# A change to a kernel

A Trainium2 kernel in raw Bass. Each change is traced through the code before it is run; then its result is given, and at the end why.

## The inputs

From the reference program:

~~~python
kernel_name = 'mk_dlrm_tower_d1_rec_r8_83f2f5'
~~~

The reference program's inputs, by name, type and shape:

~~~text
dense_ctx: float32 [1024, 16]
ids: int32 [1024, 39]
tbl_0: float32 [1000, 16]
tbl_1: float32 [12500, 16]
tbl_2: float32 [1250, 16]
tbl_3: float32 [125000, 16]
tbl_4: float32 [12500, 16]
tbl_5: float32 [1250, 16]
tbl_6: float32 [1250, 16]
tbl_7: float32 [125000, 16]
tbl_8: float32 [1000, 16]
tbl_9: float32 [1000, 16]
tbl_10: float32 [12500, 16]
tbl_11: float32 [1000, 16]
tbl_12: float32 [1250, 16]
tbl_13: float32 [1000, 16]
tbl_14: float32 [125000, 16]
tbl_15: float32 [1250, 16]
tbl_16: float32 [125000, 16]
tbl_17: float32 [125000, 16]
tbl_18: float32 [1250, 16]
tbl_19: float32 [125000, 16]
tbl_20: float32 [1250, 16]
tbl_21: float32 [1250, 16]
tbl_22: float32 [1250, 16]
tbl_23: float32 [12500, 16]
tbl_24: float32 [125000, 16]
tbl_25: float32 [125000, 16]
tbl_26: float32 [1250, 16]
tbl_27: float32 [1250, 16]
tbl_28: float32 [12500, 16]
tbl_29: float32 [12500, 16]
tbl_30: float32 [1000, 16]
tbl_31: float32 [125000, 16]
tbl_32: float32 [12500, 16]
tbl_33: float32 [1000, 16]
tbl_34: float32 [1250, 16]
tbl_35: float32 [12500, 16]
tbl_36: float32 [1250, 16]
tbl_37: float32 [1250, 16]
tbl_38: float32 [125000, 16]
W_top1: float32 [272, 512]
b_top1: float32 [512]
W_top2: float32 [512, 256]
b_top2: float32 [256]
W_top3: float32 [256, 1]
L0_rec_W0: float32 [1521, 128]
L0_rec_W1: float32 [2496, 128]
L0_rec_W2: float32 [2496, 128]
L0_rec_b0: float32 [128]
L0_rec_b1: float32 [128]
L0_rec_b2: float32 [128]
~~~

## The kernel

This version passes the check below.

~~~python
from contextlib import ExitStack
import concourse.bass as bass
from concourse import mybir
F32 = mybir.dt.float32
F32R = mybir.dt.float32r
I32 = mybir.dt.int32
U32 = mybir.dt.uint32
ALU = mybir.AluOpType
ACT = mybir.ActivationFunctionType
P = 128
B, F, D = 1024, 39, 16
L, H = 128, 64
DENSE = 16
COLS = B * D
CH = 512
QS = 4
BC = CH // D
TB = 32
FL = P // TB
MO = TB // D
MI = -(-F // (FL * MO))
GATHERS = MI * MO
CHUNKS = COLS // CH
BLOCKS = CHUNKS // QS
SHIFTS = (F + 1) // 2
SPT = P // F
P0 = SPT * F
T0 = -(-SHIFTS // SPT)
T1 = -(-F // 2)
XROWS = F + SPT * T0
LT = 4
LOADS = T1 // LT
M1, M2 = 512, 256
NAT, SPLIT, POOL = range(3)
LAG = 1
EARLY = 1
RING = (4, 4, 2)
class Job:
    def __init__(self, layer, t0, n, kind):
        self.layer, self.t0, self.n, self.kind = layer, t0, n, kind
        self.split = kind == SPLIT
        self.parts = P0 if layer == 0 else P
GROUPS = {0: "N2 S2 N2 N1",
          1: "N2 S2 N2 S2 N2 S2 N2 S2 N2 P2",
          2: "N2 S2 N2 S2 N2 S2 S2 N2 S2 P2"}
SLOT = [max(int(g[1]) for v in GROUPS.values() for g in v.split() if g[0] == k) for k in "NSP"]
def layer_jobs(layer):
    jobs, t = [], 0
    for g in GROUPS[layer].split():
        jobs.append(Job(layer, t, int(g[1]), "NSP".index(g[0])))
        t += jobs[-1].n
    assert t == (T0 if layer == 0 else T1)
    return jobs
def plan():
    first, chunk = layer_jobs(0), layer_jobs(1) + layer_jobs(0) + layer_jobs(2)
    per = []
    for kind in (NAT, SPLIT, POOL):
        n = 0
        for j in first:
            if j.kind == kind:
                j.n_before = n
                n += 1
        start = n
        for j in chunk:
            if j.kind == kind:
                j.n_before = n
                n += 1
        per.append(n - start)
        assert per[kind] * QS % RING[kind] == 0
    return first, chunk, per
def cin_tower(nc, ids, bases, table, dense_t, w_top1, b_top1, w_top2, b_top2, w_top3,
              w0a, w0b, w1, w2, b0, b1, b2, out):
    first_jobs, chunk_jobs, PER = plan()
    n1, n0 = len(layer_jobs(1)), len(layer_jobs(0))
    jobs1, jobs0, jobs2 = chunk_jobs[:n1], chunk_jobs[n1:n1 + n0], chunk_jobs[n1 + n0:]
    x_dram = nc.dram_tensor("x_rows", (XROWS, COLS), F32, kind="Internal").ap()
    with ExitStack() as ctx:
        def sb(name, shape, dt=F32):
            return ctx.enter_context(nc.sbuf_tensor(name, shape, dt))
        def pb(name):
            return ctx.enter_context(nc.psum_tensor(name, [P, CH], F32))
        def sem(name):
            return ctx.enter_context(nc.semaphore(name))
        ids_all = sb("ids_all", [P, CHUNKS, GATHERS], I32)
        bases_sb = sb("bases_sb", [P, GATHERS], I32)
        rows_all = sb("rows_all", [P, CHUNKS, GATHERS], I32)
        rows_now = sb("rows_now", [P, GATHERS], I32)
        emb = sb("emb", [P, GATHERS * D])
        x_t = sb("x_t", [P, MI * TB])
        x_self = sb("x_self", [P, CH])
        x_shift = sb("x_shift", [P, T0, CH])
        x_pair = sb("x_pair", [P, T1, CH])
        kinds = (NAT, SPLIT, POOL)
        z = [[sb(f"z{k}_{i}", [P, SLOT[k], CH]) for i in range(RING[k])] for k in kinds]
        z_hi = [sb(f"z_hi{i}", [P, SLOT[SPLIT], CH], F32R) for i in range(RING[SPLIT])]
        z_lo = [sb(f"z_lo{i}", [P, SLOT[SPLIT], CH], F32R) for i in range(RING[SPLIT])]
        r01 = sb("r01", [P, CH])
        r2 = sb("r2", [P, CH])
        fold = sb("fold", [P, CH])
        sum01 = sb("sum01", [P, B])
        sum2 = sb("sum2", [P, B])
        dense = sb("dense", [DENSE, B])
        bias = [sb(f"bias{i}", [P, 1]) for i in range(3)]
        all_jobs = layer_jobs(0) + layer_jobs(1) + layer_jobs(2)
        w_at, s_at, n_nat, n_split = {}, {}, 0, 0
        for j in all_jobs:
            if j.split:
                s_at[j.layer, j.t0] = n_split
                n_split += j.n
            else:
                w_at[j.layer, j.t0] = n_nat
                n_nat += j.n
        w_nat = sb("w_nat", [P, n_nat, L])
        w_hi = sb("w_hi", [P, n_split, L], F32R)
        w_lo = sb("w_lo", [P, n_split, L], F32R)
        stage = x_pair[:].rearrange("p t (a l) -> p (t a) l", l=L)
        w0_a, w0_b = stage[0:P0, 0:T0, :], stage[0:P0, T0:2 * T0, :]
        w_raw = stage[:, 2 * T0:2 * T0 + n_split, :]
        def w_dst(j):
            return w_raw[:, s_at[j.layer, j.t0]:][:, 0:j.n, :] if j.split else w_nat[:, w_at[j.layer, j.t0]:][:, 0:j.n, :]
        wt1 = x_shift[:, 0:3, :]
        wt2 = x_shift[:, 3:5, :].rearrange("p a (k n) -> p (a k) n", n=M2)
        y_sb = x_shift[0:1, 5:7, :].rearrange("p a n -> p (a n)")
        wt3 = x_self[:, 0:M2 // P]
        bt1 = x_self[:, 8:8 + M1 // P]
        bt2 = x_self[:, 16:16 + M2 // P]
        hid1 = [x_pair[:, 0:4, :], x_pair[:, 4:8, :]]
        hid2 = z[SPLIT]
        h1, h2 = sb("h1", [P, CH]), sb("h2", [P, CH])
        ps = [pb("ps_layer0"), pb("ps_layer1"), pb("ps_layer2")]
        ps_m = [pb(f"ps_m{i}") for i in range(4)]
        ids_in = sem("ids_in")
        small_in = sem("small_in")
        w0_in = sem("w0_in")
        w_in = sem("w_in")
        w0_made = sem("w0_made")
        pads_zero = sem("pads_zero")
        w_hi_made = sem("w_hi_made")
        w_split_made = sem("w_split_made")
        rows_made = sem("rows_made")
        rows_copied = sem("rows_copied")
        emb_in = sem("emb_in")
        t_made = sem("t_made")
        x_stored = sem("x_stored")
        x_self_in = sem("x_self_in")
        x_pair_in = [sem(f"x_pair_in{g}") for g in range(LOADS)]
        z_made = [sem(f"z_made{k}") for k in kinds]
        hi_made = sem("hi_made")
        lo_made = sem("lo_made")
        z_used = [sem(f"z_used{k}") for k in kinds]
        h_made = [sem("h1_made"), sem("h2_made")]
        ps0_free = sem("ps0_free")
        r01_made = sem("r01_made")
        r01_used = sem("r01_used")
        r2_made = sem("r2_made")
        r2_used = sem("r2_used")
        folded = sem("folded")
        top_in = sem("top_in")
        ps_m_made = sem("ps_m_made")
        ps_m_read = sem("ps_m_read")
        out_stored = sem("out_stored")
        ps_free = [ps0_free, r01_made, r2_made]
        passed = {nc.sync: sem("sp_passed"), nc.gpsimd: sem("pool_passed"), nc.tensor: sem("pe_passed")}
        TOP = M1 // P + M2 // P + 1
        W_DMAS = n1 + len(jobs2) + 2
        X_STORE = 16 * (-(-F // MI) - (-(XROWS - F) // MI))
        def place(job, c):
            absent = job.layer == 2 and type(c) is int and c == CHUNKS - 1
            return job.n_before - absent * sum(j.kind == job.kind for j in jobs0)
        def count(job, c):
            return place(job, c) + 1 if c is None else c * PER[job.kind] + place(job, c) + 1
        def ring(job, c, q):
            return (place(job, c) + (0 if c is None else q * PER[job.kind])) % RING[job.kind]
        def wait_made(eng, job, c):
            wait_apart(eng, z_made[job.kind], count(job, c))
        def wait_used(eng, job, c):
            eng.wait_ge(z_used[job.kind], count(job, c) + RING[job.kind])
        def wait_apart(eng, s, value):
            eng.wait_ge(s, value)
            eng.sem_inc(passed[eng], 1)
        def blocks(eng, body):
            with eng.Fori(0, BLOCKS - 1) as i:
                body(i, False)
            body(BLOCKS - 1, True)
        def x_cols(row0, dims, c):
            return bass.AP(x_dram.tensor, c * CH + row0 * COLS,
                           [[s * COLS, n] for s, n in dims] + [[1, CH]])
        block = ctx.enter_context(nc.Block())
        @block.sync
        def _(sp):
            sp.dma_start(ids_all[:], ids).then_inc(ids_in, 16)
            sp.dma_start(bases_sb[:], bases).then_inc(ids_in, 16)
            sp.dma_start(w0_a, w0a).then_inc(w0_in, 16)
            sp.dma_start(w0_b, w0b).then_inc(w0_in, 16)
            for w, jobs in ((w1, layer_jobs(1)), (w2, layer_jobs(2))):
                for j in jobs:
                    full = min(j.n, F // 2 - j.t0)
                    sp.dma_start(w_dst(j)[:, 0:full, :], w[j.t0 * P:(j.t0 + full) * P, :].rearrange(
                        "(t p) l -> p t l", p=P)).then_inc(w_in, 16)
                sp.dma_start(w_dst(j)[0:H, full, :], w[(T1 - 1) * P:F * H, :]).then_inc(w_in, 16)
            for i, b in enumerate((b0, b1, b2)):
                sp.dma_start(bias[i][:], b.rearrange("(p o) -> p o", o=1)).then_inc(small_in, 16)
            sp.dma_start(dense[:], dense_t).then_inc(small_in, 16)
            def store_x(c):
                wait_apart(sp, t_made, c + 1)
                for first, end in ((0, F), (F, XROWS)):
                    for u in range(FL * MO):
                        n = min(MI, end - first - u * MI)
                        if n > 0:
                            dst = bass.AP(x_dram.tensor, c * CH + (first + u * MI) * COLS,
                                          [[BC, D], [COLS, n], [1, BC]])
                            sp.dma_start(dst, x_t[u * D:(u + 1) * D, 0:n * BC].rearrange(
                                "d (f b) -> d f b", b=BC)).then_inc(x_stored, 16)
            def load_shift(c):
                for j in range(SPT):
                    rows = slice(j * F, (j + 1) * F)
                    sp.dma_start(x_self[rows], x_cols(0, [[1, F]], c)).then_inc(x_self_in, 16)
                    sp.dma_start(x_shift[rows], x_cols(j, [[1, F], [SPT, T0]], c)).then_inc(x_self_in, 16)
            def load_pair(g, c):
                t = g * LT
                for odd in range(2):
                    sp.dma_start(x_pair[odd * H:(odd + 1) * H, t:t + LT, :],
                                 x_cols(2 * t + odd, [[0, H], [2, LT]], c)).then_inc(x_pair_in[g], 16)
            def load_top():
                for k in range(2):
                    sp.dma_start(wt1[:, k, :], w_top1[k * P:(k + 1) * P, :]).then_inc(top_in, 16)
                sp.dma_start(wt1[0:DENSE, 2, :], w_top1[2 * P:, :]).then_inc(top_in, 16)
                sp.dma_start(wt2, w_top2.rearrange("(k p) n -> p k n", p=P)).then_inc(top_in, 16)
                sp.dma_start(wt3, w_top3).then_inc(top_in, 16)
                sp.dma_start(bt1, b_top1).then_inc(top_in, 16)
                sp.dma_start(bt2, b_top2).then_inc(top_in, 16)
            store_x(0)
            sp.wait_ge(x_stored, X_STORE)
            load_shift(0)
            sp.wait_ge(w_split_made, 1)
            for g in range(LOADS):
                load_pair(g, 0)
            store_x(1)
            for j in first_jobs:
                wait_made(sp, j, None)
            def body(i, last):
                for q in range(QS):
                    c = i * QS + q
                    if last and q == QS - 1:
                        load_top()
                        break
                    wait_apart(sp, x_stored, X_STORE * (c + 2))
                    load_shift(c + 1)
                    loaded = 0
                    for n, j in enumerate(jobs2):
                        wait_made(sp, j, c)
                        if n == 0:
                            for j0 in jobs0:
                                wait_made(sp, j0, c)
                            if not (last and q == QS - 2):
                                store_x(c + 2)
                        while loaded < LOADS and (loaded + 1) * LT <= j.t0 + j.n:
                            load_pair(loaded, c + 1)
                            loaded += 1
            blocks(sp, body)
            sp.wait_ge(ps_m_read, 2 * TOP)
            sp.dma_start(out.rearrange("b o -> o b"), y_sb).then_inc(out_stored, 16)
            sp.wait_ge(out_stored, 16)
        @block.gpsimd
        def _(pool):
            pool.sem_inc(r01_used, 1)
            pool.sem_inc(r2_used, 1)
            pool.wait_ge(ids_in, 32)
            nc.gpsimd.tensor_tensor(rows_all[:], ids_all[:],
                                    bases_sb[:].rearrange("p (o m) -> p o m", o=1).broadcast_to([P, CHUNKS, GATHERS]),
                                    ALU.add).then_inc(rows_made, 1)
            pool.wait_ge(rows_made, 1)
            def gather(c):
                if not (type(c) is int and c == 0):
                    wait_apart(pool, t_made, c)
                nc.gpsimd.tensor_copy(rows_now[:], rows_all[:, bass.ds(c, 1), :].rearrange(
                    "p o m -> p (o m)")).then_inc(rows_copied, 1)
                wait_apart(pool, rows_copied, c + 1)
                for m in range(GATHERS):
                    nc.gpsimd.indirect_dma_start(
                        out=emb[:, m * D:(m + 1) * D], out_offset=None, in_=table,
                        in_offset=bass.IndirectOffsetOnAxis(ap=rows_now[:, m:m + 1].bitcast(U32), axis=0),
                    ).then_inc(emb_in, 16)
            for c in range(3):
                gather(c)
            def pool_products(jobs, c, q, h):
                for j in jobs:
                    if j.kind == POOL:
                        wait_apart(pool, h_made[j.layer - 1], c + 1)
                        for load in range(j.t0 // LT, -(-(j.t0 + j.n) // LT)):
                            wait_apart(pool, x_pair_in[load], 32 * (c + 1))
                        wait_apart(pool, z_used[POOL], count(j, c))
                        nc.gpsimd.tensor_tensor(
                            z[POOL][ring(j, c, q)][:, 0:j.n, :], x_pair[:, j.t0:j.t0 + j.n, :],
                            h[:].rearrange("p (o n) -> p o n", o=1).broadcast_to([P, j.n, CH]),
                            ALU.mult).then_inc(z_made[POOL], 1)
            def sum_dims(which, total, r, made, used, c):
                wait_apart(pool, made, c + 2)
                n, level = CH // 2, 0
                nc.gpsimd.tensor_tensor(fold[:, 0:n], r[:, 0:n], r[:, n:2 * n], ALU.add).then_inc(used, 1)
                wait_apart(pool, used, c + 2)
                at = 0
                while n > 2 * BC:
                    n //= 2
                    nc.gpsimd.tensor_tensor(fold[:, at + 2 * n:at + 3 * n], fold[:, at:at + n],
                                            fold[:, at + n:at + 2 * n], ALU.add).then_inc(folded, 1)
                    at, level = at + 2 * n, level + 1
                    wait_apart(pool, folded, c * 6 + which * 3 + level)
                nc.gpsimd.tensor_tensor(total[:, bass.ds(c * BC, BC)], fold[:, at:at + BC],
                                        fold[:, at + BC:at + 2 * BC], ALU.add).then_inc(folded, 1)
                wait_apart(pool, folded, c * 6 + which * 3 + 3)
            def body(i, last):
                for q in range(QS):
                    c = i * QS + q
                    pool_products(jobs1, c, q, h1)
                    sum_dims(0, sum01, r01, r01_made, r01_used, c)
                    if not (last and q + 3 >= QS):
                        gather(c + 3)
                    pool_products(jobs2, c, q, h2)
                    sum_dims(1, sum2, r2, r2_made, r2_used, c)
            blocks(pool, body)
        @block.scalar
        def _(act):
            for free in ps_free:
                act.sem_inc(free, 1)
            act.wait_ge(w0_made, 2)
            act.wait_ge(w_in, W_DMAS * 16)
            nc.scalar.activation(w_hi[:], w_raw, ACT.Copy).then_inc(w_hi_made, 1)
            act.wait_ge(small_in, 64)
            def split_hi(job, c, q):
                if job.split:
                    n, kind = count(job, c), job.kind
                    act.wait_ge(z_made[kind], n)
                    act.wait_ge(z_used[kind], n)
                    k = ring(job, c, q)
                    nc.scalar.activation(z_hi[k][0:job.parts, 0:job.n, :], z[kind][k][0:job.parts, 0:job.n, :],
                                         ACT.Copy).then_inc(hi_made, 1)
            def relu_h(layer, h, last_job, c):
                wait_used(act, last_job, c)
                nc.scalar.activation(h[0:H, :], ps[layer][0:H, :], ACT.Relu, bias=bias[layer][0:H, :])
                nc.scalar.activation(h[H:P, :], ps[layer][0:H, :], ACT.Relu,
                                     bias=bias[layer][0:H, :]).then_inc(h_made[layer], 1)
            def relu_direct0(c):
                act.wait_ge(r01_used, c + 1)
                nc.scalar.activation(r01[0:H, :], ps[0][H:P, :], ACT.Relu,
                                     bias=bias[0][H:P, :]).then_inc(ps_free[0], 1)
            def relu2(c):
                wait_used(act, jobs2[-1], c)
                act.wait_ge(r2_used, c + 1)
                nc.scalar.activation(r2[:], ps[2][:], ACT.Relu, bias=bias[2][:]).then_inc(r2_made, 1)
            last_split = [j for j in jobs2 if j.split][-1]
            assert last_split.t0 >= M1 // P
            def relu_top(n, to, bias_m, m):
                act.wait_ge(ps_m_made, n + 1)
                nc.scalar.activation(to, ps_m[n % 4][:], ACT.Relu, bias=bias_m[:, m:m + 1]).then_inc(ps_m_read, 1)
            early = [j for j in jobs1 if j.split][:EARLY]
            for j in first_jobs:
                split_hi(j, None, 0)
            relu_h(0, h1, first_jobs[-1], None)
            for j in early:
                split_hi(j, 0, 0)
            def body(i, last):
                for q in range(QS):
                    c = i * QS + q
                    end = last and q == QS - 1
                    relu_direct0(c)
                    for j in jobs1:
                        if j not in early:
                            split_hi(j, c, q)
                    if not end:
                        for j in jobs0:
                            split_hi(j, c, q)
                    relu_h(1, h2, jobs1[-1], c)
                    nc.scalar.activation(r01[H:P, :], ps[1][H:P, :], ACT.Relu,
                                         bias=bias[1][H:P, :]).then_inc(r01_made, 1)
                    for g, j in enumerate(jobs2):
                        split_hi(j, c, q)
                        if j is last_split and end:
                            act.wait_ge(top_in, 7 * 16)
                            for m in range(M1 // P):
                                relu_top(m, hid1[0][:, m, :], bt1, m)
                        if g == len(jobs2) // 2 and not end:
                            relu_h(0, h1, jobs0[-1], c)
                    if not end:
                        for j in early:
                            split_hi(j, c + 1, q + 1)
                    relu2(c)
            blocks(act, body)
            for half_b in range(2):
                n = half_b * TOP
                if half_b:
                    for m in range(M1 // P):
                        relu_top(n + m, hid1[1][:, m, :], bt1, m)
                for m in range(M2 // P):
                    relu_top(n + M1 // P + m, hid2[half_b][:, m, :], bt2, m)
                act.wait_ge(ps_m_made, n + TOP)
                nc.scalar.activation(y_sb[:, half_b * CH:(half_b + 1) * CH], ps_m[(n + TOP - 1) % 4][0:1, :],
                                     ACT.Copy).then_inc(ps_m_read, 1)
        @block.vector
        def _(dve):
            dve.sem_inc(lo_made, RING[SPLIT])
            nc.vector.memset(w_dst(jobs1[-1])[H:P, jobs1[-1].n - 1, :], 0.0)
            pads = nc.vector.memset(w_dst(jobs2[-1])[H:P, jobs2[-1].n - 1, :], 0.0)
            for j in first_jobs:
                if j.split:
                    pads = nc.vector.memset(w_dst(j)[96:P], 0.0)
            pads.then_inc(pads_zero, 1)
            dve.wait_ge(pads_zero, 1)
            dve.wait_ge(w0_in, 32)
            for j in first_jobs:
                w0_sum = nc.vector.tensor_tensor(w_dst(j)[0:P0], w0_a[:, j.t0:j.t0 + j.n, :],
                                                 w0_b[:, j.t0:j.t0 + j.n, :], ALU.add)
            w0_sum.then_inc(w0_made, 2)
            def split_w_lo():
                dve.wait_ge(w_hi_made, 1)
                nc.vector.tensor_tensor(w_lo[:], w_raw, w_hi[:].bitcast(F32),
                                        ALU.subtract).then_inc(w_split_made, 1)
            def product(job, c, q, x, h):
                n, k = count(job, c), ring(job, c, q)
                if job.split:
                    dve.wait_ge(lo_made, n)
                else:
                    dve.wait_ge(z_used[NAT], n)
                rows = job.parts
                nc.vector.tensor_tensor(z[job.kind][k][0:rows, 0:job.n, :], x,
                                        h.rearrange("p (o n) -> p o n", o=1).broadcast_to([rows, job.n, CH]),
                                        ALU.mult).then_inc(z_made[job.kind], 1)
            def split_lo(job, c, q):
                dve.wait_ge(hi_made, count(job, c))
                k, rows = ring(job, c, q), job.parts
                nc.vector.tensor_tensor(z_lo[k][0:rows, 0:job.n, :], z[SPLIT][k][0:rows, 0:job.n, :],
                                        z_hi[k][0:rows, 0:job.n, :].bitcast(F32),
                                        ALU.subtract).then_inc(lo_made, 1)
            def layer(jobs, c, q, h, wait_x):
                pending = []
                for g, j in enumerate(jobs):
                    if j.kind == POOL:
                        continue
                    wait_x(g)
                    x = x_shift[0:P0, j.t0:j.t0 + j.n, :] if j.layer == 0 else x_pair[:, j.t0:j.t0 + j.n, :]
                    product(j, c, q, x, h)
                    if j.kind == SPLIT:
                        pending.append((g, j))
                    if pending and pending[0][0] <= g - LAG:
                        split_lo(pending.pop(0)[1], c, q)
                for _, j in pending:
                    split_lo(j, c, q)
            def layer0(jobs, c, q, chunk):
                def wait_x(g):
                    if g == 0:
                        dve.wait_ge(x_self_in, 2 * SPT * 16 * (chunk + 1))
                layer(jobs, c, q, x_self[0:P0], wait_x)
            def transpose_x(c):
                dve.wait_ge(emb_in, 16 * GATHERS * (c + 1))
                if not (type(c) is int and c == 0):
                    dve.wait_ge(x_stored, X_STORE * c)
                nc.vector.transpose(x_t[:], emb[:]).then_inc(t_made, 1)
            transpose_x(0)
            split_w_lo()
            transpose_x(1)
            layer0(first_jobs, None, 0, 0)
            def body(i, last):
                for q in range(QS):
                    c = i * QS + q
                    dve.wait_ge(h_made[0], c + 1)
                    def wait_pair(g):
                        j = jobs1[g]
                        for load in range(-(-j.t0 // LT), -(-(j.t0 + j.n) // LT)):
                            dve.wait_ge(x_pair_in[load], 32 * (c + 1))
                    layer(jobs1, c, q, h1[:], wait_pair)
                    if not (last and q == QS - 1):
                        layer0(jobs0, c, q, c + 1)
                    if not (last and q >= QS - 2):
                        transpose_x(c + 2)
                    dve.wait_ge(h_made[1], c + 1)
                    layer(jobs2, c, q, h2[:], lambda g: None)
            blocks(dve, body)
        @block.tensor
        def _(pe):
            for k in kinds:
                pe.sem_inc(z_used[k], RING[k])
            def contract(jobs, c, q, bank, free):
                pe.wait_ge(ps_free[bank], free)
                for j in jobs:
                    n, k, rows = count(j, c), ring(j, c, q), j.parts
                    if j.split:
                        pe.wait_ge(lo_made, n + RING[j.kind])
                        s = s_at[j.layer, j.t0]
                        passes = ((w_hi, s, z_hi[k]), (w_lo, s, z_hi[k]), (w_hi, s, z_lo[k]))
                    else:
                        pe.wait_ge(z_made[j.kind], n)
                        passes = ((w_nat, w_at[j.layer, j.t0], z[j.kind][k]),)
                    for t in range(j.n):
                        for p, (w, at, v) in enumerate(passes):
                            mm = nc.tensor.matmul(
                                ps[bank][:], w[0:rows, at + t, :], v[0:rows, t, :],
                                start=j is jobs[0] and t == 0 and p == 0,
                                stop=j is jobs[-1] and t == j.n - 1 and p == len(passes) - 1)
                    mm.then_inc(z_used[j.kind], 1)
            pe.wait_ge(w0_made, 2)
            pe.wait_ge(w_split_made, 1)
            contract(first_jobs, None, 0, 0, 1)
            pe.wait_ge(w_in, W_DMAS * 16)
            def top(n, terms, first=True, last=True):
                if first and n >= 4:
                    pe.wait_ge(ps_m_read, n - 3)
                for k, (w, v) in enumerate(terms):
                    mm = nc.tensor.matmul(ps_m[n % 4][0:w.shape[-1], :], w, v, start=first and k == 0,
                                          stop=last and k == len(terms) - 1)
                if last:
                    mm.then_inc(ps_m_made, 1)
            def maps01(half_b, m):
                cols = slice(half_b * CH, (half_b + 1) * CH)
                return [(wt1[0:DENSE, 2, m * P:(m + 1) * P], dense[:, cols]), (wt1[:, 0, m * P:(m + 1) * P], sum01[:, cols])]
            def maps2(half_b, m):
                return [(wt1[:, 1, m * P:(m + 1) * P], sum2[:, half_b * CH:(half_b + 1) * CH])]
            def hidden2_y(half_b):
                n = half_b * TOP + M1 // P
                pe.wait_ge(ps_m_read, n)
                for m in range(M2 // P):
                    top(n + m, [(wt2[:, k, m * P:(m + 1) * P], hid1[half_b][:, k, :]) for k in range(M1 // P)])
                n += M2 // P
                pe.wait_ge(ps_m_read, n)
                top(n, [(wt3[:, k:k + 1], hid2[half_b][:, k, :]) for k in range(M2 // P)])
            def body(i, last):
                for q in range(QS):
                    c = i * QS + q
                    contract(jobs1, c, q, 1, c + 1)
                    if not (last and q == QS - 1):
                        contract(jobs0, c, q, 0, c + 2)
                    else:
                        pe.wait_ge(top_in, 7 * 16)
                        pe.wait_ge(folded, 6 * CHUNKS // 2)
                        for m in range(M1 // P):
                            top(m, maps01(0, m) + maps2(0, m))
                    contract(jobs2, c, q, 2, c + 1)
            blocks(pe, body)
            hidden2_y(0)
            pe.wait_ge(folded, 6 * CHUNKS - 3)
            for m in range(M1 // P):
                top(TOP + m, maps01(1, m), last=False)
            pe.wait_ge(folded, 6 * CHUNKS)
            for m in range(M1 // P):
                top(TOP + m, maps2(1, m), first=False)
            hidden2_y(1)
def pair_rows():
    import numpy as np
    a = np.full((T0, SPT, F), -1)
    b = np.full((T0, SPT, F), -1)
    for t in range(T0):
        for j in range(SPT):
            s = t * SPT + j
            if s < SHIFTS:
                for f in range(F):
                    g = (f + s) % F
                    a[t, j, f] = f * F + g
                    if s:
                        b[t, j, f] = g * F + f
    return a, b
def kernel(**inputs):
    import numpy as np
    import concourse.bacc as bacc
    from concourse.bass_utils import run_bass_kernel_spmd
    nc = bacc.Bacc("TRN2", target_bir_lowering=False, num_devices=1)
    arrays = {}
    def give(name, a):
        a = np.ascontiguousarray(a)
        arrays[name] = a
        return nc.dram_tensor(name, a.shape, mybir.dt.from_np(a.dtype), kind="ExternalInput").ap()
    w0 = np.asarray(inputs["L0_rec_W0"])
    w0 = np.concatenate([w0, np.zeros((1, L), w0.dtype)])
    pairs = [w0[rows].transpose(1, 2, 0, 3).reshape(P0, T0, L) for rows in pair_rows()]
    tables = [np.asarray(inputs[f"tbl_{f}"]) for f in range(F)]
    ids = np.asarray(inputs["ids"])
    spare = FL * MO * MI - F
    ids = np.concatenate([ids, np.zeros((B, spare), ids.dtype)], axis=1)
    ids = ids.reshape(CHUNKS, BC, FL, MO, MI).transpose(2, 1, 0, 4, 3).reshape(P, CHUNKS, GATHERS)
    first = np.array([sum(t.shape[0] for t in tables[:f]) for f in range(F)] + [0] * spare, ids.dtype)
    first = np.broadcast_to(first.reshape(FL, 1, MO, MI).transpose(0, 1, 3, 2), (FL, BC, MI, MO)).reshape(P, GATHERS)
    args = [
        give("ids", ids),
        give("bases", first),
        give("table", np.concatenate(tables)),
        give("dense_t", np.asarray(inputs["dense_ctx"]).T),
        give("w_top1", np.asarray(inputs["W_top1"])),
        give("b_top1", np.asarray(inputs["b_top1"]).reshape(M1 // P, P).T),
        give("w_top2", np.asarray(inputs["W_top2"])),
        give("b_top2", np.asarray(inputs["b_top2"]).reshape(M2 // P, P).T),
        give("w_top3", np.asarray(inputs["W_top3"]).reshape(M2 // P, P).T),
        give("w0a", pairs[0]),
        give("w0b", pairs[1]),
        give("w1", np.asarray(inputs["L0_rec_W1"])),
        give("w2", np.asarray(inputs["L0_rec_W2"])),
        give("b0", np.asarray(inputs["L0_rec_b0"])),
        give("b1", np.asarray(inputs["L0_rec_b1"])),
        give("b2", np.asarray(inputs["L0_rec_b2"])),
    ]
    out = nc.dram_tensor("y", (B, 1), F32, kind="ExternalOutput").ap()
    cin_tower(nc, *args, out)
    r = run_bass_kernel_spmd(nc, [arrays], core_ids=[0])
    return r.results[0]["y"]
~~~

## The check

Each version is built for the chip and then run in the instruction-level simulator with its race detector on. The run must end, and the outputs must be finite and agree with the reference within bounds. A version can fail by a data race, a semaphore race, a deadlock, NaN or inf, wrong values, a read of memory that it has not written, or a refusal by the build. The simulator fills memory that was never written with NaN and refuses most reads of bytes that still belong to an earlier tile. The race detector takes semaphore waits and drains, with what follows from them, as order. Queue order serves between TensorE's matmuls and transposes, except in the row-tile case below; on another engine it does not order a compute instruction's write after an earlier compute instruction's read, whatever the distance. It also counts as data races, when nothing orders them, two engines on one PSUM bank and 32-partition quadrant, reads included; two matmuls from different row tiles of one tiling mode into one bank and quadrant; and two Pool instructions in which different Q7 cores both read or both write the same 16 partitions, the cores being counted from each operand's start partition. A wait on an engine's compute instruction covers its earlier compute instructions. Most reads of SBUF or PSUM bytes last written under another tensor's name are refused, padding included.

## Change 1, to the kernel above

~~~diff
--- before.py
+++ after.py
@@ -34,15 +34,15 @@
 NAT, SPLIT, POOL = range(3)
 LAG = 1
 EARLY = 1
-RING = (4, 4, 2)
+RING = (4, 4, 4)
 class Job:
     def __init__(self, layer, t0, n, kind):
         self.layer, self.t0, self.n, self.kind = layer, t0, n, kind
         self.split = kind == SPLIT
         self.parts = P0 if layer == 0 else P
 GROUPS = {0: "N2 S2 N2 N1",
-          1: "N2 S2 N2 S2 N2 S2 N2 S2 N2 P2",
-          2: "N2 S2 N2 S2 N2 S2 S2 N2 S2 P2"}
+          1: "N2 S2 N2 S2 N2 S2 P2 S2 S2 P2",
+          2: "N2 S2 N2 S2 N2 S2 P2 S2 S2 P2"}
 SLOT = [max(int(g[1]) for v in GROUPS.values() for g in v.split() if g[0] == k) for k in "NSP"]
 def layer_jobs(layer):
     jobs, t = [], 0
@@ -283,17 +283,18 @@
                     ).then_inc(emb_in, 16)
             for c in range(3):
                 gather(c)
+            def pool_jobs(jobs):
+                return [j for j in jobs if j.kind == POOL]
             def pool_products(jobs, c, q, h):
                 for j in jobs:
-                    if j.kind == POOL:
-                        wait_apart(pool, h_made[j.layer - 1], c + 1)
-                        for load in range(j.t0 // LT, -(-(j.t0 + j.n) // LT)):
-                            wait_apart(pool, x_pair_in[load], 32 * (c + 1))
-                        wait_apart(pool, z_used[POOL], count(j, c))
-                        nc.gpsimd.tensor_tensor(
-                            z[POOL][ring(j, c, q)][:, 0:j.n, :], x_pair[:, j.t0:j.t0 + j.n, :],
-                            h[:].rearrange("p (o n) -> p o n", o=1).broadcast_to([P, j.n, CH]),
-                            ALU.mult).then_inc(z_made[POOL], 1)
+                    wait_apart(pool, h_made[j.layer - 1], c + 1)
+                    for load in range(j.t0 // LT, -(-(j.t0 + j.n) // LT)):
+                        wait_apart(pool, x_pair_in[load], 32 * (c + 1))
+                    wait_apart(pool, z_used[POOL], count(j, c))
+                    nc.gpsimd.tensor_tensor(
+                        z[POOL][ring(j, c, q)][:, 0:j.n, :], x_pair[:, j.t0:j.t0 + j.n, :],
+                        h[:].rearrange("p (o n) -> p o n", o=1).broadcast_to([P, j.n, CH]),
+                        ALU.mult).then_inc(z_made[POOL], 1)
             def sum_dims(which, total, r, made, used, c):
                 wait_apart(pool, made, c + 2)
                 n, level = CH // 2, 0
@@ -312,11 +313,12 @@
             def body(i, last):
                 for q in range(QS):
                     c = i * QS + q
-                    pool_products(jobs1, c, q, h1)
+                    pool_products(pool_jobs(jobs1), c, q, h1)
                     sum_dims(0, sum01, r01, r01_made, r01_used, c)
+                    pool_products(pool_jobs(jobs2)[0:1], c, q, h2)
                     if not (last and q + 3 >= QS):
                         gather(c + 3)
-                    pool_products(jobs2, c, q, h2)
+                    pool_products(pool_jobs(jobs2)[1:], c, q, h2)
                     sum_dims(1, sum2, r2, r2_made, r2_used, c)
             blocks(pool, body)
         @block.scalar
~~~

### Trace

1. The diff, in order.
   - `RING` goes from (4, 4, 2) to (4, 4, 4). It touches the `z2_*` buffers, the initial `z_used[POOL]` increment and ring indices.
   - `GROUPS[1]` and `GROUPS[2]` both become "N2 S2 N2 S2 N2 S2 P2 S2 S2 P2". This alters job kinds, counts per chunk, `n_nat`, `n_split`, and which engine reads which `x_pair` columns after which waits.
   - `pool_jobs` is new, and `pool_products` loses its `if j.kind == POOL`.
   - In Pool's `body`, the first POOL job of layer 2 moves ahead of `gather(c + 3)` and the second stays after it.

2. Constants. F = 39 gives T1 = 20, SPT = 3, T0 = 7, LT = 4 and LOADS = 5. Layers 1 and 2 each sum to 20, so the assertion holds. Start positions are N@0, S@2, N@4, S@6, N@8, S@10, P@12, S@14, S@16, P@18. Per chunk, NAT = 3+3+3 = 9, SPLIT = 5+1+5 = 11 and POOL = 4. Times QS these are 36, 44 and 16, all divisible by 4, so `assert per[kind] * QS % RING[kind] == 0` passes.

3. Space. Two more POOL slots of 2*512*4 bytes add 8192. `n_nat` goes 27 to 25 and `n_split` 20 to 22, which adds 512 net over `w_nat`, `w_hi` and `w_lo`. The full sum is about 183 KB per partition against roughly 208 KiB usable, so it fits. `w_raw` occupies stage entries 14 to 36 of 160, inside `x_pair[:, 0:5]`.

4. Does the POOL ring protect its slots? PE starts `z_used[POOL]` at 4. Pool waits `z_used[POOL] >= count(j, c)`, for example 4c+3 for the first layer 2 job, which means 4c-1 uses, exactly the earlier owner of that slot. Slots are 0 to 3 in each chunk. PE takes jobs in order P@12, P@18 of layer 1, then of layer 2, and Pool makes them in that order. `place` subtracts no POOL jobs in the last chunk, since layer 0 has none. This holds.

5. Does moving the Pool product ahead of `gather(c + 3)` form a cycle? The product waits for `h_made[1] >= c + 1`, `x_pair_in[3]` and an old use. `sum_dims(0, ...)` just before it already needs `r01_made`, which ACT issues after `relu_h(1, ...)`. `gather(c+3)` waits `t_made >= c + 3`, from `transpose_x(c + 2)`, which DVE issues before it needs `h_made[1]`. No edge returns to Pool's product, so there is no cycle.

6. Can the SPLIT counts deadlock? SPLIT numbers in chunk c are 1–5 for layer 1, 6 for layer 0 and 7–11 for layer 2. ACT's `split_hi` of number n needs use n-4. Number 6 needs 2 (S@6, ahead of any POOL job on PE). Number 8 needs 4 (S@14, after P@12, which Pool makes without ACT's later work). Number 11 needs 7. The early job of chunk c+1 needs number 8 of chunk c, which is S@6 of layer 2. In NAT, jobs2 needs uses 3, 4, 5, which lie in jobs1 and jobs0. Everything proceeds.

7. SP's reloads. `load_pair(3, c+1)` is issued after S@14 of layer 2 is made, with P@12 awaited before it. `load_pair(4, c+1)` follows P@18. POOL products of layer 1 are earlier Pool instructions, covered by the later `z_made[POOL]` wait. The write-after-read side closes.

8. Who waits for the arrival of each load before DVE reads it? The two layers are taken separately.
   - Layer 1 uses `wait_pair`, with `for load in range(-(-j.t0 // LT), -(-(j.t0 + j.n) // LT))`. This yields only a load beginning in the job.
   - N@0: range(0, 1), load 0. S@2: range(1, 1), none. N@4: load 1. S@6: none. N@8: load 2. S@10: none.
   - P@12: `if j.kind == POOL: continue` stands before `wait_x(g)`, so range(3, 4) is never run on DVE.
   - S@14: range(4, 4), since ceil(14/4) = 4 and ceil(16/4) = 4. None.
   - S@16: range(4, 5), load 4.
   So DVE issues no wait on `x_pair_in[3]`, yet S@14 reads `x_pair[:, 14:16, :]`, which `load_pair(3, c)` writes (columns 12 to 16). In the earlier grouping an N2 job on DVE stood at 12 and waited for load 3.

9. Is the read ordered some other way? Take c = 0. Before S@14, DVE has waited `h_made[0] >= 1`, loads 0 to 2, `lo_made >= n`, and `hi_made` for earlier splits. `h_made[0]` follows PE's `first_jobs`, whose products on DVE read `x_shift` and `x_self`. The hi splits follow DVE's own products and old uses. The only waiter for `x_pair_in[3]` is Pool's P@12. Its result reaches PE through `z_made[POOL]`, and PE's uses past P@12 are needed only by later jobs: S@14 is number 4 and needs `lo_made >= 4`, already the initial value. SP issues the load but does not wait for it. Loads 0 to 2 do not order load 3: the Trainium skill's DMA page states that DMAs on the same engine or queue are not ordered and that only the completion semaphore is.

10. A middle trip, c = 5. `load_pair(3, 5)` is issued once S@14 of layer 2 in chunk 4 is made. DVE's layer 1 product of chunk 5 at S@14 waits `h_made[0] >= 6`, the earlier loads and lo counts from chunk 4 or earlier. None implies `x_pair_in[3] >= 192`. The last trip is the same. Layer 2's S@14 read is safe, because `h_made[1]` follows PE's use of layer 1's P@12, which follows Pool's wait for load 3.

11. Could the failure show first as NaN? At c = 0, columns 14 to 16 are first written by load 3; the staging reached only column 5. That load is issued before the layer 0 products, so in time it has probably landed. The missing order is there on every schedule, while stale or unwritten bytes depend on timing.

12. Remaining places. `hid1[0]` overwrites columns 0 to 4 after `last_split` (t0 = 16) is made, past their readers. `relu2` waits on P@18 through PE, which covers all uses. GpSimd operands are all SBUF. Weighing: space, rings and cycles close. The forecast is a detector report of DVE's layer 1 read of `x_pair[:, 14:16, :]` against the DMA of load 3.

Verdict before the run: it fails with a data race (chance of passing: 3 in 100).

### Result

The version failed with a data race.

~~~text
RaceCondition: Single-core race (core 0)
READ(x_pair) without proper synchronization with prior op WRITE(x_pair) that updates x_pair_in3 to 16, but this READ only waited on x_pair_in3 >= 0. The prior op is SDMA packets on HWDGE queue of SP (qSPDynamicHW) engines 0,1,2,3,4,5,6,7,8,9,10,11,12,13,14,15 (#55 on engine 0).
Prior Instruction I-111 :  SP DMACopy out=[dt.float32@x_pair_set+6144:[[10240, 64], [512, 4], [1, 512]]] in=[dt.float32@x_rows_set+393216:[[0, 64], [32768, 4], [1, 512]]] queue=qSPDynamicHW mode=Copy oob_is_err=True cce_op=AluOpType.bypass single_packet=False ant_dge_precooked=False  update:S[x_pair_in3]+=16
Current Instruction I-2628 : DVE TensorTensor wait:S[lo_made]>=R[DVE_tmp_2625] out=[dt.float32@z1_0_set:[[1024, 128], [1, 1024]]] in=[dt.float32@x_pair_set+7168:[[10240, 128], [1, 1024]], dt.float32@h1_set:[[512, 128], [0, 2], [1, 512]]] op=AluOpType.mult  update:S[z_made1]++1
~~~

## Trying a fix

Steps 8 and 9 found this fault. I-2628 is DVE's product of S@14: x_pair offset 7168 is 14 columns of 512. I-111 is one half of load 3, offset 6144, column 12. The wait on x_pair_in3 is >= 0 because `wait_pair` counts only loads that begin inside a DVE job, and P@12 is skipped.

~~~diff
--- before.py
+++ after.py
@@ -468,5 +468,5 @@
                     def wait_pair(g):
                         j = jobs1[g]
-                        for load in range(-(-j.t0 // LT), -(-(j.t0 + j.n) // LT)):
+                        for load in range(j.t0 // LT, -(-(j.t0 + j.n) // LT)):
                             dve.wait_ge(x_pair_in[load], 32 * (c + 1))
                     layer(jobs1, c, q, h1[:], wait_pair)
~~~

Rounding down gives S@14 range(3, 4), so DVE waits for 32 * (c + 1) on load 3 before reading it. S@2, S@6 and S@10 repeat waits already met. No cycle arises: SP issues load 3 after the previous chunk's layer 2 S@14, and its next increments come after this wait. Layer 2 on DVE inherits the order. The regrouped jobs may still hide a second fault, but rings, weight counts and reloads close, so a pass is likely. Chance of passing: 90 in 100.

The patched version passed the check.

The pass confirms the cure under the check; the patched version was not run on a chip. The waits that S@2, S@6 and S@10 repeat add no order, since DVE has already passed each count. The grouping, the four POOL slots and the new Pool order all stay. Pool's own load loop already rounds down, so no other place needs mending.

## Why change 1 failed

The deciding rule is on the Trainium skill's DMA page: only the full completion count says that a DMA's data has landed, so loads 0 to 2 do not order load 3. Before the change, an N2 job at 12 ran load 3's wait on DVE, and the later jobs there relied on it. A chip could read stale columns; whether timing would hide it was not run.

The trace in hindsight. The forecast of the trace was right, and by the real cause; steps 8 and 9 decided it.

Step 3 slips in three places. The weights add 1024 bytes net (-1024 for `w_nat`, +1024 each for `w_hi` and `w_lo`), not 512. The listed buffers come to about 201,000 bytes per partition (196 KiB), not 183 KB, which still fits. `stage` has 80 entries, four to a column, so its 36 entries reach `x_pair[:, 0:9]`, not `0:5`. Step 11 repeats that slip, but columns 14 to 16 are still untouched.

One clause of step 9 is false. S@14 is number 4 within its chunk, but `count` includes the SPLIT job of `first_jobs`, so at c = 0 it needs `lo_made >= 5`, one past the initial 4. That one is DVE's own `split_lo` of that SPLIT job, which waits for no part of load 3, so the conclusion stands.

The patched version's pass supports the closings of steps 4 to 7 under the check. Step 11's doubt is settled as to the report: a race was reported first.

To carry over. When a job moves to another engine, list the DMA waits its old engine performed for it, and check that later jobs left on that engine which read the same load are still ordered after its full count, by their own wait on its semaphore or through another wait that follows one, as layer 2's S@14 is through `h_made[1]`.
